# A change to a kernel

A Trainium2 kernel in raw Bass. Each change is traced through the code before it is run; then its result is given, and at the end why.

## The inputs

The reference program's inputs, by name, type and shape:

~~~text
x: float32 [3125, 128]
src: int32 [100000]
dst: int32 [100000]
L0_gnn_Wl0: float32 [128, 256]
L0_gnn_bl0: float32 [256]
L0_gnn_Wr0: float32 [128, 256]
L0_gnn_Wl1: float32 [256, 128]
L0_gnn_bl1: float32 [128]
L0_gnn_Wr1: float32 [256, 128]
L0_gnn_scale0: float32 []
L0_gnn_scale1: float32 []
L1_gnn_in_W: float32 [128, 128]
L1_gnn_in_b: float32 [128]
L1_gnn_dn_W: float32 [3, 128, 128]
L1_gnn_dn_b: float32 [3, 128]
L1_gnn_dn_g: float32 [3, 128]
L1_gnn_dn_beta: float32 [3, 128]
L1_gnn_pool_w: float32 [3, 128]
L1_gnn_bot_W: float32 [128, 128]
L1_gnn_bot_b: float32 [128]
L1_gnn_up_W: float32 [3, 256, 128]
L1_gnn_up_b: float32 [3, 128]
L1_gnn_up_g: float32 [3, 128]
L1_gnn_up_beta: float32 [3, 128]
L1_gnn_out_W: float32 [128, 128]
L1_gnn_out_b: float32 [128]
~~~

## The kernel

This version passes the check below. Parts that the changes do not touch are left out, as marked.

~~~python
from contextlib import ExitStack
import concourse.bass as bass
from concourse import mybir
ALU = mybir.AluOpType
ACT = mybir.ActivationFunctionType
AX = mybir.AxisListType
F32 = mybir.dt.float32
F16 = mybir.dt.float16
BF16 = mybir.dt.bfloat16
FP8 = mybir.dt.float8e4
I32 = mybir.dt.int32
U32 = mybir.dt.uint32
P = 128
NODES, FEAT, EDGES = 3125, 128, 100000
TILES = -(-NODES // P)
TAIL = NODES - (TILES - 1) * P
PAD = TILES * P
# ... lines 18 to 24 left out
CHUNKS = SLOTS // P
# ... lines 26 to 49 left out
DMA = 16
# ... lines 51 to 55 left out
LEVEL_NODES = (NODES, NODES // 2, NODES // 4, NODES // 8)
CONVS = (("in", 0, 0, 1, None), ("dn", 0, 1, 1, 0), ("dn", 1, 2, 1, 1), ("dn", 2, 3, 1, 2), ("bot", 3, 4, 1, None),
         ("up", 2, 5, 2, 0), ("up", 1, 7, 2, 1), ("up", 0, 9, 2, 2), ("out", 0, 11, 1, None))
W_SLOTS = 12
POOLED = (2, 3, 4)
# ... lines 61 to 66 left out
PACKINGS = 2
LEVEL_TILES = tuple(-(-n // P) for n in LAYOUT_NODES)
# ... lines 69 to 73 left out
X_PARTS = ((4 * P, HALF, NODES), (3 * P, 8 * P, LEVEL_NODES[1]), (2 * P, LEVEL_NODES[2]))
# ... lines 75 to 80 stand in the diff
assert BOTH_ROW >= PAD // 4 + NODE_ROW[0]
# ... lines 82 to 96 left out
def half_parts(level):
    middle = LEVEL_TILES[level] // 8 * 4
# ... lines 99 to 104 stand in the diff
def before(counts, i):
    return sum(counts[:i])
# ... lines 107 to 111 left out
TANH_CLAMP = 7.99881172180175781
BELOW_1 = 1.0 - 2.0 ** -24
TANH_P = (-2.76076847742355e-16, 2.00018790482477e-13, -8.60467152213735e-11, 5.12229709037114e-08,
          1.48572235717979e-05, 6.37261928875436e-04, 4.89352455891786e-03)
TANH_Q = (1.19825839466702e-06, 1.18534705686654e-04, 2.26843463243900e-03, 4.89352518554385e-03)
FAN = 16
WHOLE_STEPS = (4096, 256, 16, 1)
INDEX_STEPS = WHOLE_STEPS[1:]
def score_keys(level):
    return [(2 * level + half, WHOLE_STEPS) for half in range(2)]
def tie_keys(level):
    return [k for lv in range(level - 1, -1, -1) for k in score_keys(lv)] + [(6, INDEX_STEPS)]
def gnn_kernel(nc, a, out):
    with ExitStack() as ctx:
        def sb(name, shape, dt):
            return ctx.enter_context(nc.sbuf_tensor(name, shape, dt))
# ... lines 128 to 138 left out
        node_table = [None] + [dram(f"node_table{lv}", (LEVEL_TILES[lv] * P, NODE_ROW[lv]), F32) for lv in range(1, PACKINGS)]
# ... lines 140 to 147 left out
        iota_lo = sb("iota_lo", [P, P, 2], BF16)
# ... lines 149 to 154 left out
        ones_h = sb("ones_h", [P, P], BF16)
        ones_col = sb("ones_col", [P, 1], F16)
# ... lines 157 to 163 stand in the diff
        d_up = sb("d_up", [P, PACKINGS, LEVEL_TILES[1]], F32)
        last_real = sb("last_real", [P, 3], F16)
# ... lines 166 to 169 left out
        ones = sb("ones", [P, P], F32)
# ... lines 171 to 175 left out
        tiny = sb("tiny", [P, 12, TILES], F32)
        dcol = sb("dcol", [P, 4, 2, TILES], F32)
        kept16 = sb("kept16", [P, TILES], BF16)
        keys = sb("keys", [P, 7, TILES], F32)
        pool_norm = sb("pool_norm", [P, 3], F32)
        steps_iota = sb("steps_iota", [P, 4, FAN], F32)
        search = sb("search", [P, 64], F32)
# ... lines 183 to 187 left out
        tie = sb("tie", [P, 1], I32)
# ... lines 189 to 256 left out
        def r34(at, words):
            return region34[:, at:at + words]
# ... lines 259 to 262 left out
        packed_adj = [None] + [fp8_rows(at, LEVEL_TILES[lv] * ROW[lv] // 4).rearrange("p (t n) -> p t n", n=ROW[lv])
                               for lv, at in ((1, 5408), (2, 10816))]
        packed_adj.append(packed_adj[2])
        half_at = ((3808, 7808), (6618, 8282), (6618, 7514))
        node_rows = [r34(0, LEVEL_TILES[lv] * NODE_ROW[lv]).rearrange("p (t f) -> p t f", f=NODE_ROW[lv]) for lv in range(3)]
        packed_rows = [None] + [r34(at, LEVEL_TILES[lv] * NODE_ROW[lv - 1]).rearrange("p (t f) -> p t f", f=NODE_ROW[lv - 1])
                                for lv, at in ((1, 1664), (2, 2100))] + [node_rows[2]]
        gathered_rows = region12[:, 0:LEVEL_TILES[1] * BOTH_ROW].rearrange("p (t w) -> p t w", w=BOTH_ROW)[:, :, PAD // 4:PAD // 4 + NODE_ROW[0]]
        packed_keys = keys[:, 2:6, 0:LEVEL_TILES[1]].rearrange("p k t -> p t k")
        search_at = (3328, 1768, 952)
        picks_at = (11028, 3100, 1100)
# ... lines 274 to 291 left out
        psum = ctx.enter_context(nc.psum_tensor("psum", [P, 8, 512], F32))
# ... lines 293 to 304 left out
        dve_step = sem("dve_step")
# ... lines 306 to 330 left out
        kept_ready = sem("kept_ready")
# ... lines 332 to 360 left out
        totals_in = sem("totals_in")
        totals_out = sem("totals_out")
# ... lines 363 to 378 left out
        node_rows_out = sem("node_rows_out")
        keys_ready = sem("keys_ready")
        nodes_stored = sem("nodes_stored")
        tile_counted = sem("tile_counted")
        counts_out = sem("counts_out")
        ranks_ready = sem("ranks_ready")
        picks_ready = sem("picks_ready")
# ... lines 386 to 396 left out
        packed_deg = sem("packed_deg")
# ... lines 398 to 411 left out
        tie_ready = sem("tie_ready")
        tie_step, tie_in, tie_out = ([sem(f"{n}{lv}") for lv in range(3)] for n in ("tie_step", "tie_in", "tie_out"))
# ... lines 414 to 419 left out
        skip_out = gen_used = sem("skip_out_or_gen_used")
# ... lines 421 to 429 left out
        LN_PARTS = ((0, 14), (14, 20), (20, TILES))
# ... lines 431 to 446 left out
        ROW_PARTS = ((0, 8), (8, TILES))
# ... lines 448 to 457 left out
        C_X = [len(ends) for ends in X_ENDS]
        C_NORM = [0 if c[4] is None else 1 for c in CONVS]
        L_RAW = [len((fours if lv == 0 else threes)(LEVEL_TILES[lv])) for lv in range(3)]
# ... lines 461 to 464 left out
        SKIP_OUT = (3, 4, 8, 12)
        SKIP_GROUPS = [len((threes if lv == 0 else fours)(LEVEL_TILES[lv])) for lv in range(PACKINGS)]
        SCORED_SLOTS = (10, 3, 4)
# ... lines 468 to 474 stand in the diff
        ROW_GATHERS = [[len(range(2 * g, min(2 * g + 2, LEVEL_TILES[lv + 1]))) for g in range(7)] for lv in range(PACKINGS)]
        HALF_STORES = [[len(half_parts(lv)) * ((len(store_groups(lv)) + 1 - k) // 2) for k in range(2)] for lv in range(PACKINGS)]
# ... lines 477 to 493 left out
        def skip_sizes(p):
            level, b0, b1, bank = SKIP_PASSES[p]
            return LEVEL_TILES[level] * 2 * (b1 - b0)
# ... lines 497 to 529 left out
        def _(sp):
# ... lines 531 to 558 left out
            with sp.If(general < 1):
# ... lines 560 to 570 left out
                row = dk_dram[0].rearrange("(v t) p -> v (t p)", v=2)
# ... lines 572 to 581 stand in the diff
                            last = max(u for u, unit in enumerate(units) if unit[0] == g and unit[1] < d1) + 1
                            sp.wait_ge(act_turned, before(ACT_TURNS, lv) + (last + 1) // 2)
                            sp.wait_ge(dve_turned, before(DVE_TURNS, lv) + last // 2)
                            sp.dma_start(half_table[lv].rearrange("(d p) w -> p d w", p=P)[:, d0:d1, m0 * P // 4:(m0 + n) * P // 4],
                                         half_rows(lv, g).bitcast(I32)[:, d0:d1, :]).then_inc(half_stored[g % 2], DMA)
                    if lv < PACKINGS - 1:
                        sp.wait_ge(act_turned, before(ACT_TURNS, lv + 1))
# ... lines 589 to 633 left out
        def _(pool):
# ... lines 635 to 672 left out
            with pool.If(general < 1):
# ... lines 674 to 676 left out
                pool.wait_ge(node_rows_out, L_RAW[0])
                for lv in range(PACKINGS):
                    tiles_up = LEVEL_TILES[lv + 1]
                    pool.wait_ge(nodes_known, lv + 1)
# ... lines 681 to 687 stand in the diff
                                gather(src_block(0, m), both_table, node_of[:, 0, m:m + 1], src_gathered[g])
                            else:
                                gather(src_block(lv, m).bitcast(I32), adj_table[lv], node_of[:, lv, m:m + 1], src_gathered[g])
                    if lv == 0:
                        for g in range(len(store_groups(0))):
                            pool.wait_ge(src_gathered[g], src_arrived(0, g))
                        pool.tensor_copy(packed_rows[1][:, :, 0:P], gathered_rows[:, :, 0:P]).then_inc(rows_moved, 1)
# ... lines 695 to 701 stand in the diff
# ... lines 702 to 704 left out
                for t, signal in enumerate(UP_SIGNALS):
                    if t == 0:
                        pool.wait_ge(packed_deg, 2)
# ... lines 708 to 766 left out
        def _(dve):
            steps = [0]
            def step(ins):
# ... lines 770 to 775 stand in the diff
                step(v.tensor_tensor(half, to, to, ALU.mult))
# ... lines 777 to 981 left out
            nc.vector.tensor_tensor(flag[:], search[:, 18:19], search[:, 19:20], ALU.max).then_inc(flag_ready, 1)
            dve.wait_ge(flag_ready, 1)
            dve.wait_ge(row_ready, 1)
            for n, i in enumerate(fixed):
                _, _, slot, slots, _ = CONVS[i]
                w = weights[:, slot:slot + slots, :]
# ... lines 988 to 1012 stand in the diff
# ... lines 1013 to 1016 left out
            def early_degrees():
                d, kept, deg = dcol[:, 0, 0, :], dcol[:, 0, 1, :], tiny[:, 10, :]
# ... lines 1019 to 1161 left out
            def layers(by_edges):
# ... lines 1163 to 1221 left out
                totals = [0]
                def choose(level):
                    v = nc.vector
                    kept, chosen = dcol[:, level, 1, :], dcol[:, level + 1, 1, :]
# ... lines 1226 to 1232 stand in the diff
                    step(v.tensor_tensor(bits, bits, sign, ALU.bitwise_xor))
                    step(v.tensor_scalar(sign, bits, 16, None, ALU.arith_shift_right))
# ... lines 1235 to 1237 left out
                    equal, key, above = key_work[:, 0, :], key_work[:, 1, :], key_work[:, 2, :]
                    base, need, count = search[:, 0:1], search[:, 1:2], search[:, 2:3]
# ... lines 1240 to 1242 left out
                    def narrow(which, steps, step, total):
                        step(v.tensor_tensor(key, keys[:, which, :], equal, ALU.mult))
                        skipped = len(WHOLE_STEPS) - len(steps)
                        step(v.memset(base, 1.0 + sum(WHOLE_STEPS[:skipped])))
                        for n, size in enumerate(steps):
                            step(v.scalar_tensor_tensor(
                                compare_buf, key.rearrange("p (o t) -> p o t", o=1).broadcast_to((P, FAN, TILES)), base,
                                steps_iota[:, skipped + n, :].rearrange("p (j o) -> p j o", o=1).broadcast_to((P, FAN, TILES)),
                                ALU.subtract, ALU.is_ge))
                            total(v.tensor_reduce(search[:, 16:16 + FAN], compare_buf, AX.X, ALU.add))
                            step(v.tensor_scalar(search[:, 48:48 + FAN], psum[:, 7, 0:FAN], need, 0.0, ALU.is_ge, ALU.add, accum_out=count))
                            step(v.scalar_tensor_tensor(base, count, float(size), base, ALU.mult, ALU.add))
                        step(v.tensor_scalar(base, base, -float(sum(WHOLE_STEPS)), None, ALU.add))
                        step(v.tensor_scalar(above, key, base, 0.0, ALU.is_gt, ALU.add, accum_out=search[:, 16:17]))
                        total(v.tensor_scalar(equal, key, base, 0.0, ALU.is_equal, ALU.add, accum_out=search[:, 17:18]))
                        step(v.tensor_tensor(chosen, chosen, above, ALU.add))
                        step(v.tensor_tensor(need, need, psum[:, 7, 0:1], ALU.subtract))
                    def total(ins):
                        ins.then_inc(totals_in, 1)
                        totals[0] += 1
                        dve.wait_ge(totals_out, totals[0])
# ... lines 1264 to 1270 left out
                        def tie_link(ins):
                            ins.then_inc(tie_step[level], 1)
                            tie_counts[0] += 1
                            dve.wait_ge(tie_step[level], tie_counts[0])
                        def tie_total(ins):
                            ins.then_inc(tie_in[level], 1)
                            tie_counts[1] += 1
                            dve.wait_ge(tie_out[level], tie_counts[1])
# ... lines 1279 to 1362 left out
            def unet(add_x, scale_rows):
# ... lines 1364 to 1375 left out
                def turn(level):
                    for u in range(1, turns(level), 2):
                        e, k, bank, to, source = turn_unit(level, u)
# ... lines 1379 to 1384 left out
                        v.tensor_copy(to, source, saturate=False).then_inc(dve_turned, 1)
                def pick(level):
# ... lines 1387 to 1396 stand in the diff
                            v.tensor_scalar(x[:, t0:t0 + n], scored_group(0, g, n)[:, :, P], pool_norm[:, 0:1], None, ALU.mult).then_inc(score_ready, 1)
                            skip_low(0, max(t0 - 6, 0), min(max(t0 - 3, 0), LOWS_FIRST))
                        dve.wait_ge(score_ready, SKIP_GROUPS[0])
# ... lines 1400 to 1457 stand in the diff
                        tie_counts = [0, 0]
                        def tie_link(ins):
                            ins.then_inc(tie_step[level], 1)
                            tie_counts[0] += 1
                            dve.wait_ge(tie_step[level], tie_counts[0])
                        def tie_total(ins):
# ... lines 1464 to 1504 stand in the diff
                    dve.wait_ge(packed_deg, level)
                    step(v.tensor_scalar(deg, psum[:, 6, 64:64 + LEVEL_TILES[level]], 1.0 / COUNT, 1.0, ALU.mult, ALU.max))
                    rsqrt(d, deg, half)
                    v.tensor_tensor(d, d, dcol[:, level, 1, 0:LEVEL_TILES[level]], ALU.mult).then_inc(packed_d, 1)
# ... lines 1509 to 1937 left out
        def input_bound(pe, i, bank, rows=None):
# ... lines 1939 to 1947 left out
        def _(pe):
# ... lines 1949 to 2360 left out
            def skip_sums(p, n0, n1):
                level, b0, b1, bank = SKIP_PASSES[p]
                blocks = b1 - b0
                for n in range(n0, n1):
                    t, rest = divmod(n, 2 * blocks)
                    k, b = divmod(rest, blocks)
                    if rest == 0:
                        pe.wait_ge(skip_lo, before(LEVEL_TILES, level) + t + 1)
                    c0, width = SKIP_BLOCKS[level][b0 + b]
                    rows = adj[:, t * PAD + c0:t * PAD + c0 + width] if level == 0 else packed_adj[1][:, t, c0:c0 + width]
                    last = pe.matmul(psum[:, bank + b, 0:width], skip_parts[level][:, t, k, :], rows,
# ... lines 2372 to 2401 stand in the diff
                    pe.wait_ge(dve_turned, before(DVE_TURNS, below) + done // 2)
# ... lines 2403 to 2458 left out
            def unet():
# ... lines 2460 to 2462 left out
                for i, (kind, level, slot, slots, norm) in enumerate(CONVS):
# ... lines 2464 to 2473 left out
                    if i in POOLED:
                        below = level - 1
                        b_tiles, x = LEVEL_TILES[below], level_x[below]
                        pe.wait_ge(weights_fit, FITS + 1)
# ... lines 2478 to 2492 stand in the diff
                                else:
                                    pe.wait_ge(node_rows_out, g - RAW_RING + 1)
                                for t in range(t0, t0 + m):
# ... lines 2496 to 2521 stand in the diff
                        pe.wait_ge(xt_ready, whole)
# ... lines 2523 to 2631 left out
~~~

## The check

Each version is built for the chip and then run in the instruction-level simulator with its race detector on. The run must end, and the outputs must be finite and agree with the reference within bounds. A version can fail by a data race, a semaphore race, a deadlock, NaN or inf, wrong values, a read of memory that it has not written, or a refusal by the build. The simulator fills memory that was never written with NaN and refuses most reads of bytes that still belong to an earlier tile. The race detector takes semaphore waits and drains, with what follows from them, as order. Queue order serves between TensorE's matmuls and transposes, except in the row-tile case below; on another engine it does not order a compute instruction's write after an earlier compute instruction's read, whatever the distance. It also counts as data races, when nothing orders them, two engines on one PSUM bank and 32-partition quadrant, reads included; two matmuls from different row tiles of one tiling mode into one bank and quadrant; and two Pool instructions in which different Q7 cores both read or both write the same 16 partitions, the cores being counted from each operand's start partition. A wait on an engine's compute instruction covers its earlier compute instructions. Most reads of SBUF or PSUM bytes last written under another tensor's name are refused, padding included.

## Change 1, to the kernel above

~~~diff
--- before.py
+++ after.py
@@ -75,6 +75,7 @@
 MOST_DEGREE_ROOT = 20.0
 assert MOST_DEGREE_ROOT ** 2 > SLOTS + 1
 TURN_BANKS = 3
+NODE_MIDDLE = 1562.0
 ROW = (PAD, 13 * P, 7 * P, 4 * P)
 NODE_ROW = (P + 4, P + 6, P + 6)
 BOTH_ROW = 932
@@ -99,6 +100,9 @@
     return ((0, middle), (middle, LEVEL_TILES[level])) if middle else ((0, LEVEL_TILES[level]),)
 def full_units(level):
     return [(n, g) for n in range(LEVEL_TILES[level + 1]) for g in range(len(gather_groups(level)))]
+def pick_parts(level):
+    pairs = -(-LEVEL_TILES[level] // 2)
+    return ((0, pairs // 2), (pairs // 2, pairs))
 def turn_counts(level):
     halves, fulls = len(half_units(level)), len(full_units(level))
     return [((halves + 1 - e) // 2, (halves + fulls + 1 - e) // 2) for e in range(2)]
@@ -157,7 +161,7 @@
         lower_h = sb("lower_h", [P, P], BF16)
         slot_parts = sb("slot_parts", [P, 2, TILES], I32)
         slots_of = sb("slots_of", [P, 2, TILES + 1], BF16)
-        found = sb("found", [P, TILES, 2, LEVEL_TILES[1]], BF16)
+        found = sb("found", [P, TILES, 2, LEVEL_TILES[1]], F16)
         tile_counts = sb("tile_counts", [TILES, P], BF16)
         lane = sb("lane", [P, 1], F32)
         node_of = sb("node_of", [P, 3, LEVEL_TILES[1]], U32)
@@ -468,7 +472,7 @@
         LOWS_FIRST = 15
         SCORE_RING = 5
         RAW_RING = 4
-        RAW_ROUND = 2
+        NODE_STORES = (((0, 12, 3), (12, TILES, L_RAW[0])), ((0, LEVEL_TILES[1], L_RAW[1]),))
         RING = 3
         UP_SIGNALS = (0, 0, 0, 1, 1, 2, 2, 3, 3, 4, 4, 5, 5)
         SRC_GATHERS = [[n for _, n in store_groups(lv)] + [0] * 3 for lv in range(PACKINGS)]
@@ -572,10 +576,11 @@
                 sp.wait_ge(squared, len(LN_PARTS))
                 sp.dma_start(d_all, row[0:1, 0:COLS].broadcast_to((P, COLS))).then_inc(db_in, DMA)
                 for lv in range(PACKINGS):
-                    sp.wait_ge(node_rows_out, before(L_RAW, lv + 1))
+                    to = both_rows[:, :, PAD // 4:PAD // 4 + NODE_ROW[0]] if lv == 0 else node_table[lv].rearrange("(t p) f -> p t f", p=P)
                     sp.wait_ge(keys_ready, lv + 1)
-                    to = both_rows[:, :, PAD // 4:PAD // 4 + NODE_ROW[0]] if lv == 0 else node_table[lv].rearrange("(t p) f -> p t f", p=P)
-                    sp.dma_start(to, node_rows[lv]).then_inc(nodes_stored, DMA)
+                    for t0, t1, groups in NODE_STORES[lv]:
+                        sp.wait_ge(node_rows_out, before(L_RAW, lv) + groups)
+                        sp.dma_start(to[:, t0:t1, :], node_rows[lv][:, t0:t1, :]).then_inc(nodes_stored, DMA)
                     units = half_units(lv)
                     for g, (m0, n) in enumerate(store_groups(lv)):
                         for d0, d1 in half_parts(lv):
@@ -681,7 +686,7 @@
                     pool.wait_ge(adj_stored, DMA * (lv + 1))
                     if lv == 0:
                         pool.wait_ge(both_stored, DMA)
-                        pool.wait_ge(nodes_stored, DMA)
+                        pool.wait_ge(nodes_stored, DMA * len(NODE_STORES[0]))
                     for g, (m0, n) in enumerate(store_groups(lv)):
                         for m in range(m0, m0 + n):
                             if lv == 0:
@@ -695,7 +700,7 @@
                         pool.tensor_copy(packed_keys, gathered_rows[:, :, P:P + 4]).then_inc(rows_moved, 1)
                         pool.wait_ge(rows_moved, 2)
                     else:
-                        pool.wait_ge(nodes_stored, DMA * (lv + 1))
+                        pool.wait_ge(nodes_stored, DMA * before([len(stores) for stores in NODE_STORES], lv + 1))
                         for m in range(tiles_up):
                             gather(packed_rows[lv + 1][:, m, :], node_table[lv], node_of[:, lv, m:m + 1], nodes_gathered)
                     for g in range(len(store_groups(lv))):
@@ -770,6 +775,10 @@
                 ins.then_inc(dve_step, 1)
                 steps[0] += 1
                 dve.wait_ge(dve_step, steps[0])
+            def mark(ins):
+                ins.then_inc(dve_step, 1)
+                steps[0] += 1
+                return steps[0]
             def rsqrt(to, of, half):
                 v = nc.vector
                 step(v.tensor_scalar(to.bitcast(I32), of.bitcast(I32), -0.5, RSQRT_MAGIC, ALU.mult, ALU.add))
@@ -988,25 +997,34 @@
                 row = psum[:, 4 + n // 4:5 + n // 4, n % 4 * P:(n % 4 + 1) * P].broadcast_to((P, slots, P))
                 nc.vector.tensor_tensor(w, w, row, ALU.mult).then_inc(weights_fit, 1)
             general = dve.value_load(flag[0:1, 0:1], min_val=0, max_val=1)
-            def tanh(to, x, p, x2):
+            def tanh(to, x, p, x2, high, low, inverse):
                 v = nc.vector
                 step(v.tensor_scalar(x, x, TANH_CLAMP, -TANH_CLAMP, ALU.min, ALU.max))
-                step(v.tensor_tensor(x2, x, x, ALU.mult))
-                step(v.tensor_scalar(p, x2, TANH_P[0], None, ALU.mult))
-                for c in TANH_P[1:-1]:
-                    step(v.scalar_tensor_tensor(p, p, c, x2, ALU.add, ALU.mult))
-                step(v.scalar_tensor_tensor(p, p, TANH_P[-1], x, ALU.add, ALU.mult))
-                step(v.tensor_scalar(to, x2, TANH_Q[0], None, ALU.mult))
-                for c in TANH_Q[1:-1]:
-                    step(v.scalar_tensor_tensor(to, to, c, x2, ALU.add, ALU.mult))
-                step(v.tensor_scalar(to, to, TANH_Q[-1], None, ALU.add))
-                step(v.reciprocal(x2, to))
-                step(v.tensor_tensor(to, p, x2, ALU.mult))
+                squared_at = mark(v.tensor_tensor(x2, x, x, ALU.mult))
+                mark(v.tensor_scalar(high, x, TANH_CLAMP, 1.0 - BELOW_1, ALU.is_ge, ALU.mult))
+                dve.wait_ge(dve_step, squared_at)
+                p_at = mark(v.tensor_scalar(p, x2, TANH_P[0], None, ALU.mult))
+                q_at = mark(v.tensor_scalar(to, x2, TANH_Q[0], None, ALU.mult))
+                for k, c in enumerate(TANH_P[1:-1]):
+                    dve.wait_ge(dve_step, p_at)
+                    p_at = mark(v.scalar_tensor_tensor(p, p, c, x2, ALU.add, ALU.mult))
+                    dve.wait_ge(dve_step, q_at)
+                    if k < 2:
+                        q_at = mark(v.scalar_tensor_tensor(to, to, TANH_Q[1 + k], x2, ALU.add, ALU.mult))
+                    elif k == 2:
+                        q_at = mark(v.tensor_scalar(to, to, TANH_Q[3], None, ALU.add))
+                    elif k == 3:
+                        q_at = mark(v.reciprocal(inverse, to))
+                    else:
+                        q_at = mark(v.tensor_scalar(low, x, -TANH_CLAMP, 1.0 - BELOW_1, ALU.is_le, ALU.mult))
+                dve.wait_ge(dve_step, p_at)
+                p_at = mark(v.scalar_tensor_tensor(p, p, TANH_P[-1], x, ALU.add, ALU.mult))
+                dve.wait_ge(dve_step, q_at)
+                mark(v.tensor_tensor(high, high, low, ALU.subtract))
+                dve.wait_ge(dve_step, p_at)
+                step(v.tensor_tensor(to, p, inverse, ALU.mult))
                 step(v.tensor_scalar(to, to, BELOW_1, -BELOW_1, ALU.min, ALU.max))
-                step(v.tensor_scalar(p, x, TANH_CLAMP, 1.0 - BELOW_1, ALU.is_ge, ALU.mult))
-                step(v.tensor_tensor(to, to, p, ALU.add))
-                step(v.tensor_scalar(p, x, -TANH_CLAMP, 1.0 - BELOW_1, ALU.is_le, ALU.mult))
-                step(v.tensor_tensor(to, to, p, ALU.subtract))
+                step(v.tensor_tensor(to, to, high, ALU.add))
             def sum_lanes(t0, t1):
                 lanes = lane_degrees[:, 0:COLS]
                 for t in range(t0, t1):
@@ -1226,7 +1244,7 @@
                     x, p, x2, th = (tiny[:, k, :] for k in range(5, 9))
                     dve.wait_ge(score_ready, level + 1)
                     step(v.tensor_scalar(x, psum[:, 7, 0:TILES], pool_norm[:, level:level + 1], None, ALU.mult))
-                    tanh(th, x, p, x2)
+                    tanh(th, x, p, x2, tiny[:, 0, :], tiny[:, 1, :], tiny[:, 2, :])
                     step(v.tensor_scalar(th, th, 0.0, None, ALU.add))
                     sign, bits = p.bitcast(I32), th.bitcast(I32)
                     step(v.tensor_scalar(sign, bits, 31, 0x7FFFFFFF, ALU.arith_shift_right, ALU.bitwise_and))
@@ -1387,10 +1405,22 @@
                     tiles_here = LEVEL_TILES[level]
                     kept = dcol[:, level, 1, 0:tiles_here]
                     x, p, x2, th = (tiny[:, k, 0:tiles_here] for k in range(5, 9))
+                    high, low, inverse, wide, both = (tiny[:, k, 0:tiles_here] for k in range(5))
                     at = search_at[level]
                     compare = r34(at, FAN * tiles_here).rearrange("p (j t) -> p j t", j=FAN)
                     at += FAN * tiles_here
                     equal, key, above, chosen = (r34(at + k * tiles_here, tiles_here) for k in range(4))
+                    base, need, count, low_base, wide_base, exact = (search[:, k:k + 1] for k in (0, 1, 2, 3, 12, 13))
+                    key_hi, key_lo = (node_rows[level][:, :, P + k] for k in range(2))
+                    mark(v.memset(base, 1.0))
+                    mark(v.memset(low_base, 1.0))
+                    mark(v.memset(need, float(LEVEL_NODES[level + 1])))
+                    if level == 0:
+                        mark(v.tensor_copy(node_rows[0][:, :, P + 3], dcol[:, 0, 0, :]))
+                        mark(v.tensor_copy(node_rows[0][:, :, P + 2], keys[:, 6, :]))
+                    elif level == 1:
+                        mark(v.tensor_copy(node_rows[1][:, :, P + 5], dcol[:, 1, 0, 0:tiles_here]))
+                        mark(v.tensor_copy(node_rows[1][:, :, P + 2:P + 5], packed_keys[:, :, 0:3]))
                     if level == 0:
                         for g, (t0, n) in enumerate(threes(tiles_here)):
                             dve.wait_ge(skip_turned, g + 1)
@@ -1400,58 +1430,65 @@
                     else:
                         dve.wait_ge(node_rows_out, before(L_RAW, level + 1))
                         step(v.tensor_scalar(x, node_rows[level][:, :, P], pool_norm[:, level:level + 1], None, ALU.mult))
-                    tanh(th, x, p, x2)
-                    step(v.tensor_scalar(th, th, 0.0, None, ALU.add))
+                    tanh(th, x, p, x2, high, low, inverse)
                     sign, bits = p.bitcast(I32), th.bitcast(I32)
-                    key_hi, key_lo = (node_rows[level][:, :, P + k] for k in range(2))
+                    low_bits = x2.bitcast(I32)
                     step(v.tensor_scalar(sign, bits, 31, 0x7FFFFFFF, ALU.arith_shift_right, ALU.bitwise_and))
                     step(v.tensor_tensor(bits, bits, sign, ALU.bitwise_xor))
-                    step(v.tensor_scalar(sign, bits, 16, None, ALU.arith_shift_right))
-                    step(v.tensor_scalar(key_hi, sign, 32769.0, None, ALU.add))
-                    step(v.tensor_scalar(sign, bits, 0xFFFF, None, ALU.bitwise_and))
-                    step(v.tensor_scalar(key_lo, sign, 1.0, None, ALU.add))
-                    if level == 0:
-                        v.tensor_copy(node_rows[0][:, :, P + 3], dcol[:, 0, 0, :])
-                        v.tensor_copy(node_rows[0][:, :, P + 2], keys[:, 6, :]).then_inc(keys_ready, 1)
-                    elif level == 1:
-                        v.tensor_copy(node_rows[1][:, :, P + 5], dcol[:, 1, 0, 0:tiles_here])
-                        v.tensor_copy(node_rows[1][:, :, P + 2:P + 5], packed_keys[:, :, 0:3]).then_inc(keys_ready, 1)
-                    else:
-                        dve.sem_inc(keys_ready, 1)
-                    base, need, count = search[:, 0:1], search[:, 1:2], search[:, 2:3]
-                    step(v.tensor_copy(equal, kept))
-                    step(v.memset(chosen, 0.0))
-                    step(v.memset(need, float(LEVEL_NODES[level + 1])))
-                    def narrow(source, steps, step, total):
-                        step(v.tensor_tensor(key, source, equal, ALU.mult))
-                        skipped = len(WHOLE_STEPS) - len(steps)
-                        step(v.memset(base, 1.0 + sum(WHOLE_STEPS[:skipped])))
-                        for n, size in enumerate(steps):
-                            step(v.scalar_tensor_tensor(
-                                compare, key.rearrange("p (o t) -> p o t", o=1).broadcast_to((P, FAN, tiles_here)), base,
-                                steps_iota[:, skipped + n, :].rearrange("p (j o) -> p j o", o=1).broadcast_to((P, FAN, tiles_here)),
-                                ALU.subtract, ALU.is_ge))
-                            total(v.tensor_reduce(search[:, 16:16 + FAN], compare, AX.X, ALU.add))
-                            step(v.tensor_scalar(search[:, 48:48 + FAN], psum[:, 7, 0:FAN], need, 0.0, ALU.is_ge, ALU.add, accum_out=count))
-                            step(v.scalar_tensor_tensor(base, count, float(size), base, ALU.mult, ALU.add))
-                        step(v.tensor_scalar(base, base, -float(sum(WHOLE_STEPS)), None, ALU.add))
-                        step(v.tensor_scalar(above, key, base, 0.0, ALU.is_gt, ALU.add, accum_out=search[:, 16:17]))
-                        total(v.tensor_scalar(equal, key, base, 0.0, ALU.is_equal, ALU.add, accum_out=search[:, 17:18]))
-                        step(v.tensor_tensor(chosen, chosen, above, ALU.add))
-                        step(v.tensor_tensor(need, need, psum[:, 7, 0:1], ALU.subtract))
+                    shifted = mark(v.tensor_scalar(sign, bits, 16, None, ALU.arith_shift_right))
+                    low_at = mark(v.tensor_scalar(low_bits, bits, 0xFFFF, None, ALU.bitwise_and))
+                    dve.wait_ge(dve_step, shifted)
+                    key_at = mark(v.scalar_tensor_tensor(key, sign, 32769.0, kept, ALU.add, ALU.mult))
+                    dve.wait_ge(dve_step, low_at)
+                    key_lo_at = mark(v.tensor_scalar(key_lo, low_bits, 1.0, None, ALU.add))
+                    dve.wait_ge(dve_step, key_at)
+                    offset = float(sum(WHOLE_STEPS))
                     lows = [LOWS_FIRST]
-                    def total(ins):
-                        ins.then_inc(totals_in, 1)
-                        totals[0] += 1
-                        more_lows(2)
-                        dve.wait_ge(totals_out, totals[0])
                     def more_lows(n):
                         if level == 0:
                             skip_low(0, lows[0], min(lows[0] + n, TILES))
                             lows[0] = min(lows[0] + n, TILES)
-                    narrow(key_hi, WHOLE_STEPS, step, total)
-                    narrow(key_lo, WHOLE_STEPS, step, total)
-                    v.tensor_tensor(tie[:], psum[:, 7, 1:2], need, ALU.is_gt).then_inc(tie_ready, 1)
+                    def look(source, start, n):
+                        step(v.scalar_tensor_tensor(
+                            compare, source.rearrange("p (o t) -> p o t", o=1).broadcast_to((P, FAN, tiles_here)), start,
+                            steps_iota[:, n, :].rearrange("p (j o) -> p j o", o=1).broadcast_to((P, FAN, tiles_here)),
+                            ALU.subtract, ALU.is_ge))
+                        v.tensor_reduce(search[:, 16:16 + FAN], compare, AX.X, ALU.add).then_inc(totals_in, 1)
+                        totals[0] += 1
+                    def reached():
+                        dve.wait_ge(totals_out, totals[0])
+                        step(v.tensor_scalar(search[:, 48:48 + FAN], psum[:, 7, 0:FAN], need, 0.0, ALU.is_ge, ALU.add, accum_out=count))
+                    for n, size in enumerate(WHOLE_STEPS):
+                        look(key, base, n)
+                        if n == 0:
+                            mark(v.tensor_scalar(wide, key, offset, 65536.0, ALU.add, ALU.mult))
+                            mark(v.tensor_copy(key_hi, key))
+                            more_lows(1)
+                        else:
+                            more_lows(2)
+                        if n == len(WHOLE_STEPS) - 1:
+                            based = mark(v.tensor_scalar(wide_base, base, 65536.0, None, ALU.mult))
+                        reached()
+                        if n < len(WHOLE_STEPS) - 1:
+                            step(v.scalar_tensor_tensor(base, count, float(size), base, ALU.mult, ALU.add))
+                    step(v.scalar_tensor_tensor(wide_base, count, 65536.0, wide_base, ALU.mult, ALU.add))
+                    step(v.scalar_tensor_tensor(both, wide, wide_base, key_lo, ALU.subtract, ALU.add))
+                    for n, size in enumerate(WHOLE_STEPS):
+                        look(both, low_base, n)
+                        if n == 0:
+                            v.memset(exact, 0.0).then_inc(keys_ready, 1)
+                        more_lows(2)
+                        reached()
+                        step(v.scalar_tensor_tensor(low_base, count, float(size), low_base, ALU.mult, ALU.add))
+                    v.tensor_scalar(kept16[:, 0:tiles_here], both, low_base, -offset, ALU.subtract, ALU.is_ge).then_inc(kept_ready, 1)
+                    step(v.tensor_scalar(search[:, 32:32 + FAN], psum[:, 7, 0:FAN], need, 0.0, ALU.is_equal, ALU.add, accum_out=exact))
+                    v.tensor_scalar(tie[:], exact, 1.0, None, ALU.is_lt).then_inc(tie_ready, 1)
+                    if level == PACKINGS:
+                        dve.wait_ge(kept_ready, level + 2)
+                        step(v.tensor_copy(dcol[:, level + 1, 1, 0:tiles_here], kept16[:, 0:tiles_here]))
+                    else:
+                        dve.wait_ge(tile_counted, level + 1)
+                        v.tensor_copy(tile_counts[0:tiles_here, :], psum[0:tiles_here, 7, 64:64 + P]).then_inc(counts_out, 1)
                     dve.wait_ge(tie_ready, level + 1)
                     tied = dve.value_load(tie[0:1, 0:1], min_val=0, max_val=1)
                     with dve.If(tied > 0):
@@ -1464,41 +1501,64 @@
                             ins.then_inc(tie_in[level], 1)
                             tie_counts[1] += 1
                             dve.wait_ge(tie_out[level], tie_counts[1])
+                        def narrow(source, steps):
+                            tie_link(v.tensor_tensor(key, source, equal, ALU.mult))
+                            skipped = len(WHOLE_STEPS) - len(steps)
+                            tie_link(v.memset(base, 1.0 + sum(WHOLE_STEPS[:skipped])))
+                            for n, size in enumerate(steps):
+                                tie_link(v.scalar_tensor_tensor(
+                                    compare, key.rearrange("p (o t) -> p o t", o=1).broadcast_to((P, FAN, tiles_here)), base,
+                                    steps_iota[:, skipped + n, :].rearrange("p (j o) -> p j o", o=1).broadcast_to((P, FAN, tiles_here)),
+                                    ALU.subtract, ALU.is_ge))
+                                tie_total(v.tensor_reduce(search[:, 16:16 + FAN], compare, AX.X, ALU.add))
+                                tie_link(v.tensor_scalar(search[:, 48:48 + FAN], psum[:, 7, 0:FAN], need, 0.0, ALU.is_ge, ALU.add, accum_out=count))
+                                tie_link(v.scalar_tensor_tensor(base, count, float(size), base, ALU.mult, ALU.add))
+                            tie_link(v.tensor_scalar(base, base, -offset, None, ALU.add))
+                            split(key, base)
+                            tie_link(v.tensor_tensor(chosen, chosen, above, ALU.add))
+                        def split(source, border):
+                            tie_link(v.tensor_scalar(above, source, border, 0.0, ALU.is_gt, ALU.add, accum_out=search[:, 16:17]))
+                            tie_total(v.tensor_scalar(equal, source, border, 0.0, ALU.is_equal, ALU.add, accum_out=search[:, 17:18]))
+                            tie_link(v.tensor_tensor(need, need, psum[:, 7, 0:1], ALU.subtract))
+                        if level == PACKINGS:
+                            dve.wait_ge(packed_deg, level + 1)
+                        else:
+                            dve.wait_ge(ranks_ready, level + 1)
+                        tie_link(v.tensor_scalar(low_base, low_base, -offset, None, ALU.add))
+                        split(both, low_base)
+                        tie_link(v.tensor_copy(chosen, above))
                         if level == 0:
-                            narrow(keys[:, 6, :], INDEX_STEPS, tie_link, tie_total)
+                            narrow(keys[:, 6, :], INDEX_STEPS)
                         for column in range((0, 3, 5)[level]):
-                            narrow(packed_keys[:, :, column] if level == 1 else packed_rows[level][:, :, P + column], INDEX_STEPS if column == (0, 2, 4)[level] else WHOLE_STEPS, tie_link, tie_total)
-                    step(v.tensor_tensor(chosen, chosen, equal, ALU.add))
-                    if level == PACKINGS:
-                        step(v.tensor_copy(dcol[:, level + 1, 1, 0:tiles_here], chosen))
-                    v.tensor_copy(kept16[:, 0:tiles_here], chosen).then_inc(kept_ready, 1)
-                    dve.wait_ge(kept_ready, level + 2)
+                            narrow(packed_keys[:, :, column] if level == 1 else packed_rows[level][:, :, P + column], INDEX_STEPS if column == (0, 2, 4)[level] else WHOLE_STEPS)
+                        tie_link(v.tensor_tensor(chosen, chosen, equal, ALU.add))
+                        if level == PACKINGS:
+                            tie_link(v.tensor_copy(dcol[:, level + 1, 1, 0:tiles_here], chosen))
+                        tie_total(v.tensor_copy(kept16[:, 0:tiles_here], chosen))
+                        if level < PACKINGS:
+                            tie_total(v.tensor_copy(tile_counts[0:tiles_here, :], psum[0:tiles_here, 7, 64:64 + P]))
                     if level == PACKINGS:
                         return
                     packed_tiles, pairs = LEVEL_TILES[level + 1], -(-tiles_here // 2)
-                    dve.wait_ge(tile_counted, level + 1)
-                    v.tensor_copy(tile_counts[0:tiles_here, :], psum[0:tiles_here, 7, 64:64 + P]).then_inc(counts_out, 1)
                     dve.wait_ge(ranks_ready, level + 1)
-                    step(v.scalar_tensor_tensor(key, psum[:, 7, 32:32 + tiles_here], 1.0, chosen, ALU.add, ALU.mult))
+                    place = x.bitcast(I32)
+                    step(v.scalar_tensor_tensor(place, psum[:, 7, 32:32 + tiles_here], float(P), kept16[:, 0:tiles_here], ALU.add, ALU.mult))
                     whole, part = slot_parts[:, 0, 0:tiles_here], slot_parts[:, 1, 0:tiles_here]
-                    step(v.tensor_scalar(part, key, -1.0, None, ALU.add))
-                    step(v.tensor_scalar(whole, part, 7, None, ALU.arith_shift_right))
-                    step(v.tensor_scalar(part, part, P - 1, None, ALU.bitwise_and))
+                    mark(v.tensor_scalar(whole, place, 7, None, ALU.arith_shift_right))
+                    step(v.tensor_scalar(part, place, P - 1, None, ALU.bitwise_and))
                     step(v.tensor_copy(slots_of[:, :, 0:tiles_here], slot_parts[:, :, 0:tiles_here]))
-                    picks = r34(picks_at[level], pairs * P).bitcast(BF16).rearrange("p (t n i) -> p t n i", n=P, i=2)
-                    in_tile, in_lane = found[:, 0:tiles_here, 0, 0:packed_tiles], found[:, 0:tiles_here, 1, 0:packed_tiles]
-                    of_tile = lambda ap: ap.rearrange("p (t o) -> p t o", o=1).broadcast_to((P, tiles_here, packed_tiles))
-                    step(v.tensor_tensor(in_lane, iota_lo[:, 0:packed_tiles, 0].rearrange("p (o n) -> p o n", o=1).broadcast_to((P, tiles_here, packed_tiles)),
-                                         of_tile(slots_of[:, 0, 0:tiles_here]), ALU.is_equal))
-                    step(v.tensor_tensor(in_tile, in_lane, of_tile(iota_lo[:, 0:tiles_here, 0]), ALU.mult))
-                    step(v.tensor_scalar(in_lane, in_lane, lane[:], None, ALU.mult))
-                    v.tensor_tensor(picks, iota_lo[:].rearrange("p (o n) i -> p o n i", o=1).broadcast_to((P, pairs, P, 2)),
-                                    slots_of[:, 1, 0:2 * pairs].rearrange("p (t o i) -> p t o i", o=1, i=2).broadcast_to((P, pairs, P, 2)),
-                                    ALU.is_equal).then_inc(picks_ready, 1)
+                    picks = r34(picks_at[level], pairs * P).bitcast(F16).rearrange("p (t n i) -> p t n i", n=P, i=2)
+                    in_tile, nodes_in = found[:, 0:tiles_here, 0, 0:packed_tiles], found[:, 0:tiles_here, 1, 0:packed_tiles]
+                    step(v.tensor_tensor(in_tile, iota_lo[:, 1:packed_tiles + 1, 0].rearrange("p (o n) -> p o n", o=1).broadcast_to((P, tiles_here, packed_tiles)),
+                                         slots_of[:, 0, 0:tiles_here].rearrange("p (t o) -> p t o", o=1).broadcast_to((P, tiles_here, packed_tiles)), ALU.is_equal))
+                    mark(v.scalar_tensor_tensor(nodes_in, keys[:, 6, 0:tiles_here].rearrange("p (t o) -> p t o", o=1).broadcast_to((P, tiles_here, packed_tiles)),
+                                                NODE_MIDDLE - 4095.0, in_tile, ALU.add, ALU.mult))
+                    for t0, t1 in pick_parts(level):
+                        v.tensor_tensor(picks[:, t0:t1], iota_lo[:].rearrange("p (o n) i -> p o n i", o=1).broadcast_to((P, t1 - t0, P, 2)),
+                                        slots_of[:, 1, 2 * t0:2 * t1].rearrange("p (t o i) -> p t o i", o=1, i=2).broadcast_to((P, t1 - t0, P, 2)),
+                                        ALU.is_equal).then_inc(picks_ready, 1)
                     dve.wait_ge(nodes_found, level + 1)
-                    above_tiles = above[:, 0:packed_tiles]
-                    step(v.tensor_scalar(above_tiles, psum[:, 6, 0:packed_tiles], float(P), None, ALU.mult))
-                    v.tensor_tensor(node_of[:, level, 0:packed_tiles], above_tiles, psum[:, 6, packed_tiles:2 * packed_tiles], ALU.add
+                    v.tensor_scalar(node_of[:, level, 0:packed_tiles], psum[:, 6, 0:packed_tiles], -1.0, NODE_MIDDLE, ALU.mult, ALU.add
                                     ).then_inc(nodes_known, 1)
                 def packed_degrees(level):
                     d, deg, half = dcol[:, level, 0, 0:LEVEL_TILES[level]], tiny[:, 10, 0:LEVEL_TILES[level]], tiny[:, 11, 0:LEVEL_TILES[level]]
@@ -2372,30 +2432,47 @@
                                      start=(t == 0 and k == 0), stop=(t == LEVEL_TILES[level] - 1 and k == 1))
                 if n1 == skip_sizes(p):
                     last.then_inc(skip_summed, 1)
-            SKIP_AHEAD = (30, 40, 32)
-            SKIP_ROUNDS = ((36, 41, 46, 51, 56, 61, 66, 71, 78, 87), (46, 52, 58, 64, 70, 76, 82, 88, 94, 100), (38, 44, 50, 56, 62, 68, 74, 80, 86, 92))
+            SKIP_AHEAD = (30, 22, 20)
+            SKIP_ROUNDS = ((36, 41, 46, 51, 56, 57, 62, 67), (28, 34, 40, 46, 52, 58, 64, 70), (26, 32, 38, 44, 50, 56, 62, 68))
+            SKIP_PICK = ((70, 72, 77, 86), (73, 75, 78, 86))
+            RAW_AT = {1: (0,), 3: (1,), 4: (2,), 5: (3, 4), 6: (5,), 7: (6,)}
+            def settle(below, again):
+                pe.wait_ge(tie_ready, below + 1)
+                tied = pe.value_load(tie[0:1, 0:1], min_val=0, max_val=1)
+                with pe.If(tied > 0):
+                    ties = 0
+                    for n in [2] + [n for _, steps in tie_keys(below) for n in [FAN] * len(steps) + [2]]:
+                        ties += 1
+                        pe.wait_ge(tie_in[below], ties)
+                        pe.matmul(psum[:, 7, 0:n], ones[:], search[:, 16:16 + n], start=True, stop=True).then_inc(tie_out[below], 1)
+                    for part in again:
+                        ties += 1
+                        pe.wait_ge(tie_in[below], ties)
+                        part().then_inc(tie_out[below], 1)
             def pack(level, below, b_tiles, n_tiles, groups):
-                pe.matmul(psum[0:b_tiles, 7, 64:64 + P], kept16[:, 0:b_tiles], ones_h[:], start=True, stop=True).then_inc(tile_counted, 1)
-                if below == 0:
-                    skip_sums(0, 87, 93)
+                skips = (0, 2)[below]
+                def tile_sums():
+                    return pe.matmul(psum[0:b_tiles, 7, 64:64 + P], kept16[:, 0:b_tiles], ones_h[:], start=True, stop=True)
+                def ranks():
+                    pe.matmul(psum[:, 7, 32:32 + b_tiles], lower_h[:], kept16[:, 0:b_tiles], start=True, stop=False)
+                    return pe.matmul(psum[:, 7, 32:32 + b_tiles], tile_counts[0:b_tiles, :], lower_h[0:b_tiles, 0:b_tiles], start=False, stop=True)
+                tile_sums().then_inc(tile_counted, 1)
+                skip_sums(skips, SKIP_PICK[below][0], SKIP_PICK[below][1])
                 pe.wait_ge(counts_out, level)
-                pe.matmul(psum[:, 7, 32:32 + b_tiles], lower_h[:], kept16[:, 0:b_tiles], start=True, stop=False)
-                pe.matmul(psum[:, 7, 32:32 + b_tiles], tile_counts[0:b_tiles, :], lower_h[0:b_tiles, 0:b_tiles], start=False, stop=True
-                          ).then_inc(ranks_ready, 1)
-                if below == 0:
-                    skip_sums(0, 93, 99)
-                pe.wait_ge(picks_ready, level)
+                ranks().then_inc(ranks_ready, 1)
+                skip_sums(skips, SKIP_PICK[below][1], SKIP_PICK[below][2])
+                settle(below, (tile_sums, ranks))
+                skip_sums(skips, SKIP_PICK[below][2], SKIP_PICK[below][3])
                 pe.wait_ge(node_rows_out, before(L_RAW, level))
-                picks = r34(picks_at[below], -(-b_tiles // 2) * P).bitcast(BF16).rearrange("p (t n i) -> p t n i", n=P, i=2)
-                for t in range(b_tiles):
-                    last = pe.matmul(psum[:, 6, 0:2 * n_tiles].rearrange("p (k m) -> p k m", k=2), picks[:, t // 2, :, t % 2], found[:, t, :, 0:n_tiles],
-                                     start=(t == 0), stop=(t == b_tiles - 1))
+                picks = r34(picks_at[below], -(-b_tiles // 2) * P).bitcast(F16).rearrange("p (t n i) -> p t n i", n=P, i=2)
+                for k, (t0, t1) in enumerate(pick_parts(below)):
+                    pe.wait_ge(picks_ready, before([2] * PACKINGS, below) + k + 1)
+                    for t in range(2 * t0, min(2 * t1, b_tiles)):
+                        last = pe.matmul(psum[:, 6, 0:n_tiles], picks[:, t // 2, :, t % 2], found[:, t, 1, 0:n_tiles],
+                                         start=(t == 0), stop=(t == b_tiles - 1))
                 last.then_inc(nodes_found, 1)
                 halves = half_units(below)
-                if below == 0:
-                    skip_sums(0, 99, skip_sizes(0))
-                else:
-                    skip_sums(2, 112, skip_sizes(2))
+                skip_sums(skips, SKIP_PICK[below][3], skip_sizes(skips))
                 def sum_degrees(n):
                     done = len(halves) + (n + 1) * len(groups)
                     pe.wait_ge(act_turned, before(ACT_TURNS, below) + (done + 1) // 2)
@@ -2478,15 +2555,13 @@
                         scored_rows(below, i - 1)
                         skips, done = (0, 2, 3)[below], SKIP_AHEAD[below]
                         skip_sums(skips, 0, done)
-                        rounds = [n for _, steps in score_keys(below) for n in [FAN] * len(steps) + [2]]
-                        for r, n in enumerate(rounds):
+                        for r in range(2 * len(WHOLE_STEPS)):
                             totals += 1
                             pe.wait_ge(totals_in, totals)
-                            pe.matmul(psum[:, 7, 0:n], ones[:], search[:, 16:16 + n], start=True, stop=True).then_inc(totals_out, 1)
+                            pe.matmul(psum[:, 7, 0:FAN], ones[:], search[:, 16:16 + FAN], start=True, stop=True).then_inc(totals_out, 1)
                             skip_sums(skips, done, SKIP_ROUNDS[below][r])
                             done = SKIP_ROUNDS[below][r]
-                            if below == 0 and 0 <= r - RAW_ROUND < L_RAW[0]:
-                                g = r - RAW_ROUND
+                            for g in RAW_AT.get(r, ()) if below == 0 else ():
                                 t0, m = fours(b_tiles)[g]
                                 if g < RAW_RING:
                                     pe.wait_ge(skip_lo, min(3 * (SCORE_RING + g + 1), TILES))
@@ -2496,26 +2571,22 @@
                                     last = pe.matmul(psum[:, 3 + g % RAW_RING, (t - t0) * P:(t - t0 + 1) * P], x[:, t * P:(t + 1) * P],
                                                      weights[:, slot, :], start=True, stop=True)
                                 last.then_inc(hw_kept, 1)
-                        pe.wait_ge(tie_ready, level)
-                        tied = pe.value_load(tie[0:1, 0:1], min_val=0, max_val=1)
-                        with pe.If(tied > 0):
-                            ties = 0
-                            rounds = [n for _, steps in tie_keys(below) for n in [FAN] * len(steps) + [2]]
-                            for n in rounds:
-                                ties += 1
-                                pe.wait_ge(tie_in[below], ties)
-                                pe.matmul(psum[:, 7, 0:n], ones[:], search[:, 16:16 + n], start=True, stop=True).then_inc(tie_out[below], 1)
-                        if below > 0:
-                            skip_sums(skips, done, 112 if below == 1 else skip_sizes(3))
+                        if below == PACKINGS:
+                            skip_sums(skips, done, skip_sizes(3))
+                            pe.wait_ge(skip_out, SKIP_OUT[3])
+                        else:
+                            skip_sums(skips, done, SKIP_PICK[below][0])
                         pe.wait_ge(kept_ready, level + 1)
                         if below == PACKINGS:
-                            pe.wait_ge(skip_out, SKIP_OUT[3])
                             pe.wait_ge(node_rows_out, before(L_RAW, level))
-                            for d in range(n_tiles):
-                                for t in range(n_tiles):
-                                    last = pe.matmul(psum[:, 6, 64 + d:65 + d], packed_adj[level][:, t, d * P:(d + 1) * P], kept16[:, t:t + 1],
-                                                     start=(t == 0), stop=(t == n_tiles - 1))
-                            last.then_inc(packed_deg, 1)
+                            def packed_sums():
+                                for d in range(n_tiles):
+                                    for t in range(n_tiles):
+                                        last = pe.matmul(psum[:, 6, 64 + d:65 + d], packed_adj[level][:, t, d * P:(d + 1) * P], kept16[:, t:t + 1],
+                                                         start=(t == 0), stop=(t == n_tiles - 1))
+                                return last
+                            packed_sums().then_inc(packed_deg, 1)
+                            settle(below, (packed_sums,))
                         else:
                             pack(level, below, b_tiles, n_tiles, groups)
                     if i == 5:
~~~

### Trace

1. The hunks, in order.
- Constants: `NODE_MIDDLE`, and `pick_parts` (halves of the tile pairs).
- `found` goes from BF16 to F16, same bytes.
- `NODE_STORES` replaces `RAW_ROUND`. The SP node store is split in two at level 0, and the `nodes_stored` thresholds on Pool follow.
- DVE gets `mark`, an increment of `dve_step` without a wait. `tanh` is rewritten over six scratch tiles, and `choose` passes `tiny` rows 0 to 2.
- `pick`: key columns are written early, the search becomes two four-round searches on `key` and `both`, `search` columns 3, 12, 13 and 32:48 come into use, and `kept_ready`, `tie_ready` and `tile_counted` move.
- The tie branch is rebuilt; ranks, slots, picks and node numbers are recomputed through `place` and `nodes_in`.
- PE: new skip schedule, `settle`, `pack` that starts before the tie is known, eight rounds of FAN columns in bank 7, `packed_sums`.

2. `tanh` hazards. `squared_at` marks x2, and `high` is marked after it. `dve.wait_ge(dve_step, squared_at)` orders x2 before `p` and `to`. `TANH_P[1:-1]` has five entries, so k runs 0 to 4.
- k=0 and k=1 apply `TANH_Q[1]` and `TANH_Q[2]`; k=2 adds `TANH_Q[3]`; k=3 takes the reciprocal into `inverse`; k=4 makes `low`.
- Each in-place update of `p` waits its own last `p_at`, and each one of `to` waits `q_at`.
- `high - low` waits the `q_at` of `low`, which is later than the mark of `high`.
- `to = p * inverse` waits the last `p_at`, later than the reciprocal's read of `to`.
The same polynomial results, and all the waits are met by increments of one engine. The removed `th + 0.0` is replaced by the final add of `high`, which is +0.0 for ordinary values, so -0.0 still becomes +0.0.

3. Is the two-part key sound? `key = (sign + 32769) * kept` lies in 0..65536. `wide_base` takes base times 65536, then adds count times 65536 with size 1, so it is the final base scaled. `both = (wide - wide_base) + key_lo` equals (key - T)*65536 + key_lo.
- For key = T it is 1..65536, exact.
- For a larger key it is at least 65537, and rounding does not bring it under.
- For a smaller key it is at most 0.
The low search over 1..65536 against the unchanged `need` therefore finds the right border. In the last round the counts do not increase with the threshold, so a count equal to `need` exists exactly when there is no tie.

4. Slots. `place = (rank + 128) * kept16`: rank 0 gives 128, whole 1, part 0; rank 1561 gives 1689, whole 13, part 25; an unkept node gives whole 0. `iota_lo[:, 1:packed_tiles + 1, 0]` compares 1 to 13, so unkept nodes match nothing. `nodes_in` is key6 + 1562 - 4095; if key6 is 4095 minus the node, its magnitude stays at or below 1562 for real nodes, which F16 holds exactly. The definition of `keys[:, 6]` is left out. Empty slots give node 1562, which is in bounds in both tables.

5. Tie counts at level 0. PE expects [2], then FAN three times and 2, then two parts: seven waits. DVE sends one `split`, three `tie_total` in `narrow`, one `split` inside it, then `kept16` and `tile_counts`: seven. They agree. For a deadlock: DVE waits `tile_counted`, which PE raises after `kept_ready`; PE waits `counts_out`, then raises `ranks_ready`, then waits `tie_ready`, already issued by DVE before its `tile_counted` wait. No cycle appears here.

6. Stores. `NODE_STORES[0]` waits three groups of four tiles for tiles 0 to 11, then all. Pool waits 32 for level 0 and 48 for level 1, matching two and one stores of 16. `RAW_AT` names groups 0 to 6 once each. `keys_ready` now rides on the memset of `exact`, a DVE instruction later than `key_hi`, `key_lo` and the early columns, so it covers them.

7. Early key columns. `node_rows[0][:, :, P + 3]` is now written before the score. Whether an earlier reader of `region34` is still busy there depends on lines left out.

8. Bank 7 during the rounds. DVE issues `tensor_reduce(...).then_inc(totals_in, 1)`; PE waits it and writes `psum[:, 7, 0:FAN]`; DVE waits `totals_out` and reads the bank in `reached()` under `step`. The next `totals_in` follows that step, so the seven changeovers are ordered both ways.

9. Bank 7 after the eighth round. DVE order is:
- `v.tensor_scalar(kept16[:, 0:tiles_here], both, low_base, ...).then_inc(kept_ready, 1)`
- `step(v.tensor_scalar(search[:, 32:32 + FAN], psum[:, 7, 0:FAN], need, 0.0, ALU.is_equal, ALU.add, accum_out=exact))`
- `v.tensor_scalar(tie[:], ...).then_inc(tie_ready, 1)`

So the second read of bank 7 comes after the increment of `kept_ready`. On PE at `below` = 0, after the eighth round: `skip_sums(skips, done, SKIP_PICK[below][0])` with n from 67 to 69, then `pe.wait_ge(kept_ready, level + 1)` with level 1, so 2. `pack` then starts with `tile_sums().then_inc(tile_counted, 1)`, a matmul into `psum[0:25, 7, 64:192]`.

Does anything hold that matmul behind the `is_equal` read? `kept_ready` reaches 2 on the `kept16` instruction itself; the former `dve.wait_ge(kept_ready, level + 2)` at level 0 uses that same value. The skip sums can wait only on `skip_lo`, for low parts issued before `kept16`: lows 15+1+2*7 already exceed 25. `tie_ready`, which would cover the read, is waited only in `settle`, after `tile_sums`, `counts_out` and `ranks`. DVE waits `tile_counted` only after its read, which orders its later copy, not this one.

10. Do the two touch one bank and quadrant? The read covers all 128 partitions of bank 7, columns 0 to 15. The write covers partitions 0 to 24, quadrant 0, columns 64 to 191 of the same bank. The columns are disjoint, yet the Trainium skill's PSUM page says a TensorE write and a VectorE read of one bank and quadrant collide whatever the address, and the check counts that pair as a race. An engine's completion covers earlier instructions only, so `kept_ready` says nothing about the read behind it.

11. Other levels. At `below` = 1 the same pair occurs with 13 partitions. At `below` = 2 PE writes bank 6 after `kept_ready`, and bank 7 only in `settle` after `tie_ready`, so that level is ordered. The later `counts_out` to `ranks` pair is behind the read, since the copy carrying `counts_out` is issued after it.

12. Ranking. The unordered pair of step 9 lies on the main path at levels 0 and 1, independent of data. The early columns of step 7 and the unseen key definition of step 4 are only open. The forecast is a data race on PSUM bank 7, between the `is_equal` read of `psum[:, 7, 0:FAN]` on DVE and `tile_sums` on PE.

Verdict before the run: it fails with a data race (chance of passing: 5 in 100).

### Result

The version failed with a data race.

~~~text
PsumBankConflict: PSUM bank conflict (core 0): PE WRITE(psum) and the earlier DVE READ(psum) both use PSUM bank 7, partitions 0-31, and nothing orders them: the earlier instruction is DVE instruction #949 and engine PE is only synchronized with DVE instructions through #948.
Prior Instruction I-3519 : DVE TensorScalarPtr out=[dt.float32@search_set+32:[[64, 128], [1, 16]], dt.float32@search_set+13:[[64, 128], [1, 1]]] in=[dt.float32@psum_set+3584:[[4096, 128], [1, 16]], dt.float32@search_set+1:[[64, 128], [1, 1]], 0] op0=AluOpType.is_equal reverse0=False op1=AluOpType.add reverse1=False apply_transpose=False is_tensor_scalar_addr=False is_scalar_tensor_tensor=False is_tensor_tensor_scan=False negate_second_output=False  update:S[dve_step]++1
Current Instruction I-14600 :  PE Matmult wait:S[kept_ready]>=2 out=[dt.float32@psum_set+3648:[[4096, 25], [1, 128]]] in=[dt.bfloat16@ones_h_set:[[128, 128], [1, 128]], dt.bfloat16@kept16_set:[[25, 128], [1, 25]]] start_tensor_calc=True stop_tensor_calc=True tile_size=(128, 32) tile_position=(0, 0)  update:S[tile_counted]++1
~~~

## Trying a fix

Step 9 found it: DVE #949 is the `is_equal` read, #948 the `kept16` write whose `kept_ready>=2` releases `tile_sums`. A repair must put the read before that increment; swapping the two instructions does so at both levels, without making `pack` wait for `tie_ready` early.

~~~diff
--- before.py
+++ after.py
@@ -1481,6 +1481,6 @@
                         reached()
                         step(v.scalar_tensor_tensor(low_base, count, float(size), low_base, ALU.mult, ALU.add))
+                    step(v.tensor_scalar(search[:, 32:32 + FAN], psum[:, 7, 0:FAN], need, 0.0, ALU.is_equal, ALU.add, accum_out=exact))
                     v.tensor_scalar(kept16[:, 0:tiles_here], both, low_base, -offset, ALU.subtract, ALU.is_ge).then_inc(kept_ready, 1)
-                    step(v.tensor_scalar(search[:, 32:32 + FAN], psum[:, 7, 0:FAN], need, 0.0, ALU.is_equal, ALU.add, accum_out=exact))
                     v.tensor_scalar(tie[:], exact, 1.0, None, ALU.is_lt).then_inc(tie_ready, 1)
                     if level == PACKINGS:
~~~

The `kept_ready` wait now covers the bank 7 read, so `tile_sums` follows it at levels 0 and 1. Neither swapped instruction uses the other's output, and the counts stay the same. `tie_ready` still comes after both, so its wait also covers the `kept16` reads of `both` and `low_base`. The remaining risk is a second fault hidden so far, likeliest in the early key columns, whose earlier users are left out. Chance of passing: 82 in 100.

The patched version passed the check.

The pass confirms that `kept_ready`, carried by an instruction behind the `is_equal` read, orders `tile_sums` after that read; the patched version was not run on a chip. It cures the fault with one swap and keeps the change, the release of PE ahead of `tie_ready` included: `kept16` only comes one DVE instruction later. The text of the try says that a repair must put the read before that increment, which is too strong: by the code, a `tie_ready` wait at the head of `pack` would also order the read before `tile_sums`.

## Why change 1 failed

The rule, from the check and the PSUM page: two engines on one bank and quadrant must be ordered, disjoint columns included, and a wait covers nothing issued after the instruction that signals it. In the kernel before, PE waited `tie_ready`, carried by the DVE's tie read of that bank, before `pack`.

The failed version can go wrong on a chip too, if the two accesses overlap in time: the PSUM page says the hardware does not arbitrate, raises `PSUM_COLLISION`, and colliding readers mostly get wrong data, which could spoil `exact` and the tie flag. It was not run on a chip.

The trace in hindsight. Steps 9 and 10 decided it, naming the same two instructions as the message. The recounts hold: 15 + 1 + 14 = 30 lows against 25 tiles, seven tie waits on each side, thresholds 32 and 48, and 1689 splitting into 13 and 25. Step 4 rested on the unprinted definition of `keys[:, 6]`, and step 7 on unprinted readers of `region34`; the patched version keeps both sets of lines, so the pass settles these two doubts for the simulator only. No second fault was claimed and none showed; step 11's same pair at `below` = 1 is mended by the same swap, since `pick` serves every level.

To carry over. When a semaphore increment moves to an earlier instruction, or a wait that used to come first is postponed, list every access to a PSUM bank, read or write, that the remaining waits no longer cover. Check that something still orders it with the other engine's accesses to that bank and quadrant, whatever the columns.
